# Router capacity-threshold search moved to two passes over 16-bit integer keys, with a retuned lag in the post-attention token pipeline

A Trainium2 kernel in raw Bass, reviewed for correctness before it was run.

## The reference

~~~python
import numpy as np
import jax
import jax.numpy as jnp
def _softmax(x, axis=-1):
    return jax.nn.softmax(x, axis=axis)
def _gelu(x):
    return jax.nn.gelu(x, approximate=True)
def _silu(x):
    return jax.nn.silu(x)
def _sigmoid(x):
    return jax.nn.sigmoid(x)
def _layernorm(x, axis=-1, eps=1e-05):
    m = jnp.mean(x, axis=axis, keepdims=True)
    v = jnp.var(x, axis=axis, keepdims=True)
    return (x - m) / jnp.sqrt(v + eps)
def _scatter_add(tgt, idx, src, axis=0):
    return tgt.at[idx].add(src)
def _segment_sum(src, seg, n):
    return jax.ops.segment_sum(src, seg, n)
kernel_name = 'mk_xattn_ffn_d1_seqx_r4_236a9b'
def setup_inputs(seed: int=0):
    np.random.seed(seed)
    _w = jnp.asarray
    def _rec_inputs():
        import jax
        import jax.numpy as jnp
        _rk = jax.random.key(seed)
        x = -0.0002928 + 1 * jax.random.normal(jax.random.fold_in(_rk, 1), (2, 1024, 256), jnp.float32)
        _lenS = 1024 - jax.random.randint(jax.random.fold_in(_rk, 7), (2,), 0, max(1, 1024 // 4) + 1, jnp.int32)
        _lenS2 = 154 - jax.random.randint(jax.random.fold_in(_rk, 8), (2,), 0, max(1, 154 // 4) + 1, jnp.int32)
        _ctx_1024P = jax.random.normal(jax.random.fold_in(_rk, 11), (2, 16, 256), jnp.float32)
        _ctx_1024c = jax.random.dirichlet(jax.random.fold_in(_rk, 511), 0.3 * jnp.ones((16,), jnp.float32), (2, 154))
        _ctx_1024t = jnp.einsum('bsk,bkd->bsd', _ctx_1024c, _ctx_1024P)
        _ctx_1024t = _ctx_1024t * jax.lax.rsqrt(jnp.mean(jnp.square(_ctx_1024t)) + 1e-12) * 0.953939
        ctx_1024 = 0.000227908 + 0.99994 * (_ctx_1024t + 0.3 * jax.random.normal(jax.random.fold_in(_rk, 611), (2, 154, 256), jnp.float32))
        return (x, ctx_1024)
    x, ctx_1024 = _rec_inputs()
    def _L0_xattn_setup():
        import jax, jax.numpy as jnp
        import numpy as np
        HEADS = 16
        key = jax.random.key(seed)
        ks = jax.random.split(key, 6)
        b, n, m, dim = (2, 512, 128, 256)
        s = dim ** (-0.5)
        return {'x': jax.random.normal(ks[0], (b, n, dim), jnp.float32), 'mem': jax.random.normal(ks[1], (b, m, dim), jnp.float32), 'Wq': jax.random.normal(ks[2], (dim, dim), jnp.float32) * s, 'Wkv': jax.random.normal(ks[3], (dim, 2 * dim), jnp.float32) * s, 'Wout': jax.random.normal(ks[4], (dim, dim), jnp.float32) * s, 'bout': jnp.zeros((dim,), jnp.float32)}
    _L0_xattn_all = _L0_xattn_setup()
    _L0_xattn_in = {k: v for k, v in _L0_xattn_all.items() if k in ('Wq', 'Wkv', 'Wout', 'bout')}
    del _L0_xattn_all
    def _L0_ffn_setup():
        import jax, jax.numpy as jnp
        import numpy as np
        key = jax.random.key(seed)
        k0, k1, k2, k3 = jax.random.split(key, 4)
        B, S, D, F, E = (8, 512, 256, 512, 8)
        x = jax.random.normal(k0, (B, S, D), dtype=jnp.float32)
        Wg = jax.random.normal(k1, (D, E), dtype=jnp.float32) * 0.02
        W1 = jax.random.normal(k2, (E, D, F), dtype=jnp.float32) * 0.02
        W2 = jax.random.normal(k3, (E, F, D), dtype=jnp.float32) * 0.02
        return {'x': x, 'Wg': Wg, 'W1': W1, 'W2': W2}
    _L0_ffn_all = _L0_ffn_setup()
    _L0_ffn_in = {k: v for k, v in _L0_ffn_all.items() if k in ('Wg', 'W1', 'W2')}
    del _L0_ffn_all
    return {'x': x, 'ctx_1024': ctx_1024, 'L0_xattn_Wq': _L0_xattn_in['Wq'], 'L0_xattn_Wkv': _L0_xattn_in['Wkv'], 'L0_xattn_Wout': _L0_xattn_in['Wout'], 'L0_xattn_bout': _L0_xattn_in['bout'], 'L0_ffn_Wg': _L0_ffn_in['Wg'], 'L0_ffn_W1': _L0_ffn_in['W1'], 'L0_ffn_W2': _L0_ffn_in['W2']}
def reference(x, ctx_1024, L0_xattn_Wq, L0_xattn_Wkv, L0_xattn_Wout, L0_xattn_bout, L0_ffn_Wg, L0_ffn_W1, L0_ffn_W2):
    import jax
    import jax.numpy as jnp
    def _L0_xattn_ref(x, mem, Wq, Wkv, Wout, bout):
        import jax, jax.numpy as jnp
        import numpy as np
        HEADS = 16
        b, n, dim = x.shape
        h = HEADS
        d = dim // h
        scale = d ** (-0.5)
        mem_len = mem.shape[1]
        q = x @ Wq
        xc = jnp.concatenate((mem, x), axis=1)
        kv = xc @ Wkv
        k, v = jnp.split(kv, 2, axis=-1)
        def to_heads(t):
            bb, nn, _ = t.shape
            return t.reshape(bb, nn, h, d).transpose(0, 2, 1, 3)
        q, k, v = (to_heads(q), to_heads(k), to_heads(v))
        dots = jnp.einsum('bhid,bhjd->bhij', q, k) * scale
        j = dots.shape[-1]
        i_idx = jnp.arange(n)[:, None]
        j_idx = jnp.arange(j)[None, :]
        mask = j_idx > i_idx + mem_len
        dots = jnp.where(mask[None, None], -jnp.inf, dots)
        attn = jax.nn.softmax(dots, axis=-1)
        out = jnp.einsum('bhij,bhjd->bhid', attn, v)
        out = out.transpose(0, 2, 1, 3).reshape(b, n, dim)
        return out @ Wout + bout
    def _L0_ffn_ref(x, Wg, W1, W2):
        import jax, jax.numpy as jnp
        import numpy as np
        B, S, D = x.shape
        E = Wg.shape[1]
        T = B * S
        cap = max(1, T // E)
        xt = x.reshape(T, D)
        logits = xt @ Wg
        probs = jax.nn.softmax(logits, axis=-1)
        pT = probs.T
        _, top_idx = jax.lax.top_k(pT, cap)
        sel = jnp.zeros((E, T), dtype=bool).at[jnp.arange(E)[:, None], top_idx].set(True)
        masked = jnp.where(sel, pT, -jnp.inf)
        assigned = sel.any(axis=0)
        tok2exp = jnp.where(assigned, jnp.argmax(masked, axis=0), jnp.argmax(pT, axis=0))
        weights = jnp.take_along_axis(probs, tok2exp[:, None], axis=1)[:, 0]
        out = jnp.zeros_like(xt)
        for e in range(E):
            gate = jnp.where(tok2exp == e, weights, 0.0)
            h = jax.nn.gelu(xt @ W1[e], approximate=False) @ W2[e]
            out = out + gate[:, None] * h
        return out.reshape(B, S, D)
    x = x + _L0_xattn_ref(_layernorm(x, axis=-1), ctx_1024, L0_xattn_Wq, L0_xattn_Wkv, L0_xattn_Wout, L0_xattn_bout)
    x = x + _L0_ffn_ref(_layernorm(x, axis=-1), L0_ffn_Wg, L0_ffn_W1, L0_ffn_W2)
    return x
_drawn_inputs = setup_inputs
def setup_inputs(seed=0):
    import zlib
    import numpy as np
    out = dict(_drawn_inputs(seed))
    spreads = {'L0_xattn_bout': (0.0, 0.1)}
    factors = {'L0_ffn_Wg': 4.095, 'L0_ffn_W1': 3.907, 'L0_ffn_W2': 3.83}
    for name, (base, spread) in spreads.items():
        noise = np.random.default_rng([zlib.crc32(name.encode()), seed]).standard_normal(out[name].shape)
        drawn = base * np.exp(spread * noise) if base else spread * noise
        out[name] = jnp.asarray(drawn.astype(out[name].dtype))
    for name, factor in factors.items():
        out[name] = (out[name] * factor).astype(out[name].dtype)
    return out
~~~

## The kernel before

This version passed the check below.

Parts that the change does not touch are left out, as marked.

~~~python
from contextlib import ExitStack
import concourse.bass as bass
from concourse import mybir
F32 = mybir.dt.float32
BF16 = mybir.dt.bfloat16
I32 = mybir.dt.int32
U32 = mybir.dt.uint32
ALU = mybir.AluOpType
ACT = mybir.ActivationFunctionType
AX = mybir.AxisListType
P = 128
NB = 2
S = 1024
M = 154
D = 256
KT = D // P
H = 16
HD = D // H
NG = 4
GH = H // NG
J = M + S
JT = -(-J // P)
JP = JT * P
QT = S // P
T = NB * S
TT = T // P
E = 8
F = 512
FT = F // P
CAP = T // E
NS = (T + E * (P - 1)) // P + 1
SCALE = float(HD) ** -0.5
EPS = 1e-5
NPROD = 6
QPART = [0, 0, 1, 1, 0, 2]
KPART = [0, 1, 0, 1, 2, 0]
LAG = 8
NPIECES = 3
XW = 2 * D
RING = 4
NS = -(-NS // RING) * RING
NS_MOST = (T // P + E // 2) // RING * RING
NOWHERE = 1 << 20
KROWS = NPROD * HD
SROWS = KROWS + 2
VC = 32
SAFE = 40.0
NEG = -1.0e30
def first_query(t):
    return max(0, t * P - M)
STEP_TILES = [[0], [1], [2], [3, 8, 9], [4, 7], [5, 6]]
assert sorted(sum(STEP_TILES, [])) == list(range(JT))
STEPS = []
for _tiles in STEP_TILES:
    _col = first_query(_tiles[0]) if len(_tiles) == 1 else 0
    STEPS.append([])
    for _t in _tiles:
        STEPS[-1].append((_t, first_query(_t), _col))
        _col += S - first_query(_t)
    assert _col <= S
NSTEP = len(STEPS)
def max_pieces(qt):
    width, out = M + P * (qt + 1), []
    while width > 0:
        n = min(512, width)
        out.append((width - n, n))
        width -= n
    return out[::-1]
NPIECE = sum(len(max_pieces(qt)) for qt in range(QT))
# ... lines 70 to 76 left out
def halves(pieces):
    cut = min(range(1, len(pieces)), key=lambda i: abs(sum(p[2] - p[1] for p in pieces[:i]) - sum(p[2] - p[1] for p in pieces[i:])))
    return pieces[:cut], pieces[cut:]
VALUE_PIECES = [halves(sorted(((t, a, z, c0 - q0) for (t, q0, c0) in step for (a, z) in split_at_bank(q0, S)),
                              key=lambda p: -p[1])) for step in STEPS]
def xattn_ffn(nc, x, ctx, Wq, Wkv, Wout, bout, Wg, W1, W2, out, rows_d, qd, kd, force_shift=False):
    es = ExitStack()
    with es:
        def sb(name, shape, dt=F32):
            return es.enter_context(nc.sbuf_tensor(name, shape, dt))
        def sem(name):
            return es.enter_context(nc.semaphore(name))
# ... lines 89 to 92 left out
        VN = NB * JT * D
        v_all = wts[:, E * KT * F + E * FT * D - VN:].rearrange("p (b t n) -> p b t n", b=NB, t=JT)
        E_EARLY = (E * FT * D - VN) // (FT * D)
# ... lines 96 to 109 left out
        c0 += D
        icol = mid[:, c0:c0 + P].bitcast(I32)
        ic2 = mid[:, c0 + P:c0 + 2 * P].bitcast(I32)
        q_st = [sb(f"q_st{i}", [SROWS, GH, S], BF16) for i in range(2)]
        k_st = [sb(f"k_st{i}", [SROWS, GH, JP], BF16) for i in range(2)]
# ... lines 115 to 140 left out
        seen = sb("seen", [P, P])
        irow = sb("irow", [P, 1], I32)
        ir2 = sb("ir2", [P, 1], I32)
        fcol = sb("fcol", [P, P])
        frow = sb("frow", [P, 4])
# ... lines 146 to 151 left out
        bnd = sb("bnd", [P, 8])
        flag = sb("flag", [P, NB], I32)
        bmax = sb("bmax", [P, NB])
        ball = sb("ball", [P, NB])
        ps = es.enter_context(nc.psum_tensor("ps", [P, 4096], F32))
# ... lines 157 to 179 left out
        heads_made = sem("heads_made")
        dve_step = sem("dve_step")
        ve_done = sem("ve_done")
        sqrt_done = sem("sqrt_done")
# ... lines 184 to 224 left out
        pt_ready = sem("pt_ready")
        cnt_done = sem("cnt_done")
        tot_ready = sem("tot_ready")
        sel_done = sem("sel_done")
        selT_ready = sem("selT_ready")
        hot_done = sem("hot_done")
# ... lines 231 to 250 left out
        JOBS = jobs_of(0) + jobs_of(1)
        NBK = 7
        QK = [n for n, j in enumerate(JOBS) if j[0] in "qk"]
        TR = [n for n, j in enumerate(JOBS) if j[0] in "tc"]
        VJ = [n for n, j in enumerate(JOBS) if j[0] == "v"]
        PER_HALF = 5
        PER_B = PER_HALF * KT
        def stores(slot, n):
            return len([i for i in range(n) if i % NPIECES == slot])
        work_at = [0]
        def work(n):
# ... lines 262 to 274 left out
        xt2_sb = piece_f[:, 4 * D:6 * D].rearrange("p (a n) -> p a n", a=2)
        w1c_sb = [piece_f[:, i * KT * F:(i + 1) * KT * F] for i in range(2)]
        TE = TT * E
        route = [[v_st[i][:, :, :, :].rearrange("p t h c -> p (t h c)"), 0] for i in range(2)]
        def rwork(i, n):
            buf, at = route[i]
            route[i][1] += n
            assert route[i][1] <= JT * GH * VC
            return buf[:, at:at + n]
        r_probs = rwork(0, TE)
        r_max = rwork(0, TT)
        r_PT = rwork(0, P)
        r_junk = rwork(0, P)
        r_eq = rwork(0, P)
        r_sel = rwork(0, P)
        r_one = rwork(0, P)
        r_tmp = rwork(0, TE)
        r_hot = rwork(0, TE)
        r_te = rwork(1, TE)
        r_inc = rwork(1, TE)
        r_reset = rwork(1, TE)
        r_exp = rwork(1, NS)
        r_i128 = rwork(1, 16)
        r_e8 = rwork(1, E)
        r_nt = rwork(1, E)
        r_end = rwork(1, E)
        r_pos = rwork(1, TT)
        r_any = rwork(1, TT)
        r_gate = rwork(1, TT)
        r_tx = rwork(1, NS * E)
        r_ge = [rwork(1, P) for _ in range(2)]
        r_hotb = rwork(1, TE // 2).bitcast(BF16)
        r_posi = sb("r_posi", [P, 2, TT], I32)
        r_posf = sb("r_posf", [P, 2, TT])
        tok1 = sb("tok1", [P, TT])
        slot_tok = sb("slot_tok", [P, NS], U32)
        slot_gate = sb("slot_gate", [P, NS])
        nowhere = sb("nowhere", [P, NS])
        more = sb("more", [P, 1], I32)
        take_ix = [sb(f"take_ix{i}", [P, 1], U32) for i in range(RING)]
        give_ix = [sb(f"give_ix{i}", [P, 1], U32) for i in range(RING)]
        zero1 = sb("zero1", [P, 1], U32)
        r_texp = sb("r_texp", [P, NS], I32)
        ROUNDS = 15
        jint = sb("jint", [P, 4], I32)
        digit = sb("digit", [P, ROUNDS, 4], I32)
        cand = sb("cand", [P, 4], I32)
        mstep = sb("mstep", [P, 1], I32)
        ndig = sb("ndig", [P, 4])
        cnt_b = sb("cnt_b", [P, 4], BF16)
        lim = sb("lim", [P, 2])
        warm = sb("warm", [1, 1])
        rec = sb("rec", [P, 2, H])
        tok = sb("tok", [P, TT], I32)
        slot_no = sb("slot_no", [P, NS], I32)
        blk = es.enter_context(nc.Block())
        @blk.sync
        def _(sp):
            xr = x.rearrange("b (t p) d -> p (b t) d", p=P)
            n = TT // 4
            for i in range(4):
                sp.dma_start(xres[:, i * n:(i + 1) * n, :], xr[:, i * n:(i + 1) * n, :]).then_inc(x_in[i], 16)
                if i == 1:
                    sp.dma_start(wq_sb[:, :, :], Wq.rearrange("(k p) n -> p k n", p=P)).then_inc(w_in, 16)
                    sp.dma_start(wkv_sb[:, :, :], Wkv.rearrange("(k p) n -> p k n", p=P)).then_inc(w_in, 16)
            sp.dma_start(wout_sb[:, :, :], Wout.rearrange("(k p) n -> p k n", p=P)).then_inc(w2_small, 16)
            sp.dma_start(wg_sb[:, :, :], Wg.rearrange("(k p) n -> p k n", p=P)).then_inc(w2_small, 16)
            sp.dma_start(bias[:, :], bout.partition_broadcast(P)).then_inc(bias_in, 16)
            def store_pieces(i0, i1):
                for i in range(i0, i1):
                    kind, b, m, n0, w = JOBS[QK[i]]
                    sp.wait_ge(mid_done, i + 1)
                    sp.wait_ge(low_done, i + 1)
                    dst = (qd if kind == "q" else kd)[b, m, :, :, n0:n0 + w]
                    sp.dma_start(dst.rearrange("c p n -> p c n"), piece[:, i % NPIECES, :, 0:w]).then_inc(qk_out[i % NPIECES], 16)
            def stage(pa, b, m):
                for c in range(NPROD):
                    for st, src, part, w in ((q_st, qd, QPART, S), (k_st, kd, KPART, J)):
# ... lines 353 to 402 left out
        def _(pool):
# ... lines 404 to 410 left out
            nc.gpsimd.iota(irow[:, :], pattern=[[0, 1]], base=0, channel_multiplier=1).then_inc(iota_made, 1)
            nc.gpsimd.iota(jint[:, :], pattern=[[1, 4]], base=0, channel_multiplier=0).then_inc(iota_made, 1)
            nc.gpsimd.iota(tok[:, :], pattern=[[P, TT]], base=1, channel_multiplier=1).then_inc(iota_made, 1)
            nc.gpsimd.iota(slot_no[:, :], pattern=[[P, NS]], base=NOWHERE, channel_multiplier=1).then_inc(iota_made, 1)
# ... lines 415 to 435 left out
            pool.wait_ge(tri_made, 1)
            nc.gpsimd.affine_select(out=tri[:, :], in_=tri[:, :], compare_op=ALU.is_ge, fill=NEG,
                                    base=0, pattern=[[-1, P]], channel_multiplier=1).then_inc(tri_made, 1)
            nc.gpsimd.memset(zero1[:, :], 0).then_inc(tri_made, 1)
# ... lines 440 to 442 left out
            def load_v(pa, b, m):
                g = 2 * m + pa
                nc.gpsimd.tensor_copy(v_st[pa][:, :, :, 0:HD],
                                      v_all[:, bass.ds(b, 1), :, bass.ds(g * (GH * HD), GH * HD)]
                                      .rearrange("p b t (h c) -> p (b t) h c", h=GH)).then_inc(v_in, 1)
            for i in range(len(QK)):
                w = JOBS[QK[i]][4]
                if i == PER_B:
                    pool.wait_ge(bias_in, 16)
                    pool.wait_ge(xn_done, TT)
                    for t in range(TT):
                        nc.gpsimd.tensor_tensor(xres[:, t, :], xres[:, t, :], bias, ALU.add).then_inc(biased, 1)
                    pool.wait_ge(vcopy_done, len(VJ) // 2)
                    for pa in range(2):
                        load_v(pa, 0, 0)
# ... lines 458 to 462 left out
            over_partitions(1)
            pool.wait_ge(vcopy_done, len(VJ))
            with pool.Fori(0, NG - 1) as it:
                for pa in range(2):
# ... lines 467 to 471 left out
            def take(u, k, at):
                nc.gpsimd.tensor_tensor(take_ix[u][:, :], slot_tok[:, bass.ds(k, 1)], zero1[:, :], ALU.add).then_inc(took, 1)
                pool.wait_ge(took, at)
                pool.sem_inc(index_there, 1)
# ... lines 476 to 478 left out
            def give(u, k, at):
                pool.wait_ge(fy_done, k + 1 + 2)
                nc.gpsimd.tensor_tensor(give_ix[u][:, :], slot_tok[:, bass.ds(k, 1)], zero1[:, :], ALU.add).then_inc(took, 1)
                pool.wait_ge(took, at)
                pool.sem_inc(index_there, 1)
# ... lines 484 to 511 left out
        def _(act):
# ... lines 513 to 517 left out
            ntr = nqk = 0
            for jn, job in enumerate(JOBS):
                act.wait_ge(proj_ready, jn + 1)
                bk, b = bank(jn % NBK), job[1]
# ... lines 522 to 529 left out
                elif job[0] == "v":
                    nc.scalar.copy(v_all[:, b, job[2]:job[2] + 2, :], bk.rearrange("p (t n) -> p t n", t=2)).then_inc(vcopy_done, 1)
                else:
                    w, sl = job[4], nqk % NPIECES
                    if nqk >= NPIECES:
# ... lines 535 to 551 left out
            with act.Fori(0, NG) as it:
                for pa in range(2):
                    exps(it * 2 + pa)
            for t in range(TT + LAG + 1):
                if t >= 1 and t <= TT:
                    act.wait_ge(ont_ready, t)
# ... lines 558 to 609 left out
        def _(pe):
# ... lines 611 to 621 left out
            for jn, job in enumerate(JOBS):
# ... lines 623 to 652 left out
                else:
                    m, n0, w = job[2:]
                    pe.wait_ge(w_in, 32)
                    pe.wait_ge(tr_done, len(TR) // 2 * (b + 1))
                    for k in range(KT):
                        w_ap = (wq_sb if job[0] == "q" else wkv_sb)[:, k, m * P:(m + 1) * P]
# ... lines 659 to 662 left out
                while normed < len(QK) and QK[normed] <= jn - 2:
# ... lines 664 to 666 left out
                    normed += 1
            pe.wait_ge(vcopy_done, len(VJ))
            pe.wait_ge(lo_done, len(QK))
            pe.wait_ge(norm_done, len(QK))
            pe.wait_ge(low_done, len(QK))
            def scores(pa, s, r, g0):
                pe.wait_ge(exp_done, (g0 * NSTEP + s) * GH + r + 1)
# ... lines 674 to 677 left out
                last.then_inc(st_ready, 1)
            def values(pa, s, g0, half):
                pieces = VALUE_PIECES[s][half]
                if s == 0:
# ... lines 682 to 686 left out
                for (t, a, z, dc) in pieces:
                    for r in range(GH):
                        last = nc.tensor.matmul(o_ps[pa][32 * r:32 * r + 32, a:z], v_st[pa][:, t, r, :],
                                                pbuf[:, s % 2, r, a + dc:z + dc],
                                                start=(t == 0), stop=(t == STEP_TILES[-1][-1]), skip_group_check=True)
                if half == 1:
                    last.then_inc(pv_done, 1)
            def maxima(pa, g0):
# ... lines 695 to 714 left out
                pe.wait_ge(sh_in[pa], g0 // 2 * (16 * GH) + 16 * GH)
            def values_before(half, pa, s, g0, before_g):
                if s > 0:
                    values(pa, s - 1, g0, half)
                elif before_g is not None:
                    values(1 - pa, NSTEP - 1, before_g, half)
            def group(pa, g0, before_g=None):
                pe.wait_ge(qk_in[pa], g0 // 2 * (16 * 2 * NPROD) + 16 * 2 * NPROD)
# ... lines 723 to 737 left out
            group(1, 2 * NG - 1, 2 * NG - 2)
            for half in range(2):
                values(1, NSTEP - 1, 2 * NG - 1, half)
            pe.wait_ge(o_free, 2 * NG + 2)
            pe.wait_ge(w2_small, 32)
# ... lines 743 to 771 left out
            def logits(t):
# ... lines 773 to 776 left out
                last.then_inc(lg_ready, 1)
            for t in range(TT + LAG + 1):
                if t < TT:
                    rows_out(t)
                if 1 <= t <= TT:
                    back(t - 1)
                if 2 <= t <= TT + 1:
                    wout(t - 2)
                if 0 <= t - LAG - 1 < TT:
                    logits(t - LAG - 1)
                if 0 <= t - LAG < TT:
                    xt2(t - LAG)
            pe.wait_ge(probs_done, 1)
            nc.tensor.transpose(bank(0)[:, 0:P], r_probs, ident[:, :]).then_inc(pt_ready, 1)
            for i in range(ROUNDS):
                pe.wait_ge(cnt_done, i + 1)
                nc.tensor.matmul(bank(1)[:, 0:3], same_e[:, :], cnt_b[:, 0:3], start=True, stop=True).then_inc(tot_ready, 1)
            pe.wait_ge(cnt_done, ROUNDS + 1)
            nc.tensor.matmul(bank(1)[:, 0:1], same_e[:, :], cnt_b[:, 0:1], start=True, stop=True)
            nc.tensor.matmul(bank(2)[:, 0:1], prev_e[:, :], cnt_b[:, 1:2], start=True, stop=True).then_inc(tot_ready, 1)
            pe.wait_ge(sel_done, 1)
            nc.tensor.transpose(bank(0)[:, 0:P], r_sel, ident[:, :]).then_inc(selT_ready, 1)
            pe.wait_ge(hot_done, 1)
            nc.tensor.matmul(bank(1)[:, 0:TE], before[:, :], r_hotb, start=True, stop=True)
# ... lines 801 to 836 left out
            def tiles(k, nth, last):
                for u in range(RING):
                    if u + 1 < RING or not last:
                        ffn_w1((u + 1) % 2, k + u + 1)
                    if u + 2 < RING or not last:
                        ffn_xt((u + 2) % RING, k + u + 2, nth if u + 2 < RING else nth + 16)
                    ffn_w2(u % 2, k + u)
            first(0, 16)
# ... lines 845 to 853 left out
        def _(v):
            steps = [0]
            def seq(ins):
                steps[0] += 1
                ins.then_inc(dve_step, 1)
                v.wait_ge(dve_step, steps[0])
            v.sem_inc(o_free, 2)
            v.sem_inc(fy_done, 2)
# ... lines 862 to 864 left out
            def statistics(t, src):
                seq(nc.vector.bn_stats(stats[:, t, :], src))
                nc.vector.bn_aggr(mv[:, t, :], stats[:, t, :]).then_inc(dve_step, 1)
                steps[0] += 1
            def variances(c, done):
                v.wait_ge(dve_step, steps[0])
                nc.vector.tensor_scalar_add(ve[:, 4 * c:4 * c + 4], mv[:, 4 * c:4 * c + 4, 1], EPS).then_inc(done, 1)
            def normalise(c, rooted, src, dst, done):
                a, w = rstd[:, 4 * c:4 * c + 4], nt1[:, 4 * c:4 * c + 4]
                v.wait_ge(rooted, c + 1)
                seq(nc.vector.reciprocal(a, a))
                seq(nc.vector.tensor_tensor(w, a, a, ALU.mult))
                seq(nc.vector.tensor_tensor(w, w, ve[:, 4 * c:4 * c + 4], ALU.mult))
                seq(nc.vector.tensor_scalar(w, w, -0.5, 1.5, ALU.mult, ALU.add))
                seq(nc.vector.tensor_tensor(a, a, w, ALU.mult))
                for t in range(4 * c, 4 * c + 4):
                    nc.vector.tensor_scalar(dst(t), src(t), mv[:, t, 0:1], rstd[:, t:t + 1],
                                            ALU.subtract, ALU.mult).then_inc(done, 1)
            def stats_in(c):
                v.wait_ge(x_in[c], 16)
                for t in range(4 * c, 4 * c + 4):
                    nc.vector.bn_stats(stats[:, t, :], xres[:, t, :]).then_inc(dve_step, 1)
                    steps[0] += 1
                v.wait_ge(dve_step, steps[0])
                for t in range(4 * c, 4 * c + 4):
                    nc.vector.bn_aggr(mv[:, t, :], stats[:, t, :]).then_inc(dve_step, 1)
                    steps[0] += 1
                variances(c, ve_done)
            def rows_in(c):
                normalise(c, sqrt_done, lambda t: xres[:, t, :], lambda t: xn[:, t, :], xn_done)
            stats_in(0)
            stats_in(1)
            rows_in(0)
            rows_in(1)
            v.wait_ge(iota_made, 5)
            def indices(op, val):
                if op is None:
                    seq(nc.vector.tensor_copy(fcol[:, :], icol))
                    seq(nc.vector.tensor_copy(frow[:, 0:1], irow[:, :]))
                else:
                    seq(nc.vector.tensor_scalar(ic2, icol, val, None, op))
                    seq(nc.vector.tensor_scalar(ir2[:, :], irow[:, :], val, None, op))
                    seq(nc.vector.tensor_copy(fcol[:, :], ic2))
                    seq(nc.vector.tensor_copy(frow[:, 0:1], ir2[:, :]))
            indices(ALU.logical_shift_right, 4)
            nc.vector.tensor_scalar(heads[:, :], fcol[:, :], frow[:, 0:1], None, ALU.is_equal).then_inc(heads_made, 1)
            v.wait_ge(heads_made, 1)
            stats_in(2)
            stats_in(3)
            def constants():
                v.wait_ge(ident_made, 2)
                nc.vector.tensor_copy(ident_b[:, :], ident[:, :]).then_inc(pad_done, 1)
                indices(ALU.bitwise_and, E - 1)
                seq(nc.vector.tensor_scalar(same_e[:, :], fcol[:, :], frow[:, 0:1], None, ALU.is_equal))
                indices(ALU.logical_shift_right, 3)
                seq(nc.vector.tensor_scalar(prev_e[:, :], fcol[:, :], frow[:, 0:1], None, ALU.is_gt))
                seq(nc.vector.tensor_tensor(prev_e[:, :], prev_e[:, :], same_e[:, :], ALU.mult))
                indices(None, 0)
                seq(nc.vector.tensor_scalar(before[:, :], fcol[:, :], frow[:, 0:1], None, ALU.is_gt))
                seq(nc.vector.tensor_scalar(seen[:, :], fcol[:, :], frow[:, 0:1], None, ALU.is_ge))
                seq(nc.vector.memset(ones_b[:, :], 1.0))
                for i in range(ROUNDS):
                    seq(nc.vector.tensor_scalar(digit[:, i, :], jint[:, :], 28 - 2 * i, None, ALU.logical_shift_left))
            def norm_max(i):
                v.wait_ge(norm_ready, i + 1)
                nc.vector.reduce_max(n2[:, i:i + 1], bank(7)[:, 0:JOBS[QK[i]][4]], AX.X).then_inc(norm_done, 1)
            def bound(b):
                v.wait_ge(norm_done, PER_B * (b + 1))
                for m in range(KT):
                    o = b * PER_B + m * PER_HALF
                    seq(nc.vector.reduce_max(bnd[:, 0:1], n2[:, o:o + 2], AX.X))
                    seq(nc.vector.reduce_max(bnd[:, 1:2], n2[:, o + 2:o + PER_HALF], AX.X))
                    seq(nc.vector.tensor_tensor(bnd[:, 2 + m:3 + m], bnd[:, 0:1], bnd[:, 1:2], ALU.mult))
                nc.vector.tensor_tensor(bmax[:, b:b + 1], bnd[:, 2:3], bnd[:, 3:4], ALU.max).then_inc(bound_done, 1)
            def set_flag(b):
                v.wait_ge(all_max, b + 1)
                limit = (SAFE / SCALE) ** 2 if not force_shift else -1.0
                nc.vector.tensor_scalar(flag[:, b:b + 1], ball[:, b:b + 1], limit, None, ALU.is_gt).then_inc(flag_done, 1)
            for i in range(len(QK)):
                if i == 1:
                    rows_in(2)
                if i == 3:
                    rows_in(3)
                if i == PER_B:
                    norm_max(i - 1)
                    bound(0)
                    constants()
                kind, b, m, n0, w = JOBS[QK[i]]
                v.wait_ge(hi_done, i + 1)
                v.wait_ge(sq_done, i + 1)
                if i >= 2:
                    v.wait_ge(low_done, i - 1)
                nc.vector.tensor_tensor(rem[:, i % 2, 0:w], bank(QK[i] % NBK)[:, 0:w],
# ... lines 958 to 962 left out
                if i == 2 * PER_B - 2:
                    set_flag(0)
            norm_max(len(QK) - 1)
            bound(1)
            set_flag(1)
            def take_maxima(pa, g0):
                i = 0
                for r in range(GH):
                    for qt in range(QT):
                        for j, (c0, w) in enumerate(max_pieces(qt)):
                            v.wait_ge(mx_ready[pa], (g0 // 2) * (GH * NPIECE) + i + 1)
                            nc.vector.reduce_max(mx[:, r, qt, j:j + 1], o_ps[pa][:, 512 * (i % 2):512 * (i % 2) + w],
# ... lines 975 to 986 left out
            def masks(g0):
                for s in range(1, NSTEP):
                    for r in range(GH):
                        v.wait_ge(exp_done, (g0 * NSTEP + s) * GH + r + 1 + 2)
                        for (t, q0, c0) in STEPS[s]:
# ... lines 992 to 995 left out
                            a = pbuf[:, s % 2, r, c0:c0 + w]
                            last = nc.vector.scalar_tensor_tensor(a, a, 3.0e38, seen[:, off:off + w], ALU.min, ALU.mult)
                        last.then_inc(mask_done, 1)
            def take_outputs(pa, g0):
# ... lines 1000 to 1021 left out
            def normalise_heads(t):
# ... lines 1023 to 1027 left out
                nc.vector.tensor_tensor(on_sb[:, t % 2, :].rearrange("p (h c) -> p h c", c=HD), src[:, :, 0:HD],
                                        rec[:, t % 2, :, None].broadcast_to([P, H, HD]), ALU.mult).then_inc(on_done, 1)
            for t in range(TT + 2):
                if t < TT:
                    normalise_heads(t)
                u = t - 2
                if u >= 0:
                    v.wait_ge(wo_ready, u + 1)
                    nc.vector.tensor_tensor(rows[:, u, D:2 * D], xres[:, u, :], bank(4 + u % 2)[:, 0:D], ALU.add).then_inc(x1_done, 1)
                    v.wait_ge(x1_done, u + 1)
                    statistics(u, rows[:, u, D:2 * D])
                    if u % 4 == 3:
                        variances(u // 4, ve2_done)
                if u % 4 == 0 and u >= 4:
                    normalise(u // 4 - 1, sqrt2_done, lambda i: rows[:, i, D:2 * D], lambda i: rows[:, i, 0:D], xn2_done)
            normalise(TT // 4 - 1, sqrt2_done, lambda i: rows[:, i, D:2 * D], lambda i: rows[:, i, 0:D], xn2_done)
            seq(nc.vector.tensor_copy(tok1[:, :], tok[:, :]))
            seq(nc.vector.tensor_copy(nowhere[:, :], slot_no[:, :]))
            seq(nc.vector.memset(r_one, 1.0))
            rs3 = r_reset.rearrange("p (e t) -> p e t", e=E)
            seq(nc.vector.memset(r_reset, 1.0))
            seq(nc.vector.memset(rs3[:, :, 0:1], 0.0))
            seq(nc.vector.tensor_scalar(r_e8, fcol[:, 0:E], -1.0, float(E), ALU.mult, ALU.add))
            seq(nc.vector.tensor_scalar(r_i128, fcol[:, 0:16], float(P), None, ALU.mult))
            seq(nc.vector.tensor_copy(cand[:, :], digit[:, 0, :]))
            v.wait_ge(lg_ready, TT)
            lg = bank(7)[:, 0:TE].rearrange("p (t e) -> p t e", e=E)
            pr = r_probs.rearrange("p (t e) -> p t e", e=E)
            seq(nc.vector.reduce_max(r_max, lg, AX.X))
            nc.vector.tensor_tensor(pr, lg, r_max[:, :, None].broadcast_to([P, TT, E]), ALU.subtract).then_inc(lsub_done, 1)
            v.wait_ge(lexp_done, 1)
            seq(nc.vector.reduce_sum(r_max, pr, AX.X))
            seq(nc.vector.reciprocal(r_max, r_max))
            nc.vector.tensor_tensor(pr, pr, r_max[:, :, None].broadcast_to([P, TT, E]), ALU.mult).then_inc(probs_done, 1)
            v.wait_ge(pt_ready, 1)
            seq(nc.vector.tensor_copy(r_PT, bank(0)[:, 0:P]))
            for i in range(ROUNDS):
                for j in range(1, 4):
                    last = nc.vector.tensor_scalar((r_ge + [r_junk])[j - 1], r_PT, cand[:, j:j + 1].bitcast(F32), 0.0, ALU.is_ge, ALU.add,
                                                   accum_out=cnt_b[:, j - 1:j])
                last.then_inc(cnt_done, 1)
                v.wait_ge(tot_ready, i + 1)
                seq(nc.vector.tensor_scalar(ndig[:, 0:3], bank(1)[:, 0:3], float(CAP) - 0.5, 0.0, ALU.is_ge, ALU.add,
                                            accum_out=ndig[:, 3:4]))
                seq(nc.vector.tensor_scalar(mstep[:, :], ndig[:, 3:4], float(1 << (28 - 2 * i)), None, ALU.mult))
                seq(nc.vector.tensor_tensor(cand[:, 0:1], cand[:, 0:1], mstep[:, :], ALU.bitwise_or))
                if i < ROUNDS - 1:
                    seq(nc.vector.tensor_tensor(cand[:, 1:4], digit[:, i + 1, 1:4], cand[:, 0:1].broadcast_to([P, 3]), ALU.bitwise_or))
            thr = cand[:, 0:1].bitcast(F32)
            seq(nc.vector.tensor_scalar(r_junk, r_PT, thr, 0.0, ALU.is_gt, ALU.add, accum_out=cnt_b[:, 0:1]))
            nc.vector.tensor_scalar(r_eq, r_PT, thr, 0.0, ALU.is_equal, ALU.add, accum_out=cnt_b[:, 1:2]).then_inc(cnt_done, 1)
            v.wait_ge(cnt_done, ROUNDS + 1)
            seq(nc.vector.tensor_tensor_scan(r_junk, r_one, r_eq, 0.0, ALU.mult, ALU.add))
            v.wait_ge(tot_ready, ROUNDS + 1)
            seq(nc.vector.tensor_copy(lim[:, 1:2], bank(2)[:, 0:1]))
            seq(nc.vector.tensor_scalar(lim[:, 0:1], bank(1)[:, 0:1], -1.0, float(CAP), ALU.mult, ALU.add))
            seq(nc.vector.tensor_tensor(lim[:, 0:1], lim[:, 0:1], lim[:, 1:2], ALU.subtract))
            seq(nc.vector.scalar_tensor_tensor(r_eq, r_junk, lim[:, 0:1], r_eq, ALU.is_le, ALU.mult))
            nc.vector.scalar_tensor_tensor(r_sel, r_PT, thr, r_eq, ALU.is_gt, ALU.add).then_inc(sel_done, 1)
            v.wait_ge(selT_ready, 1)
            t3 = r_tmp.rearrange("p (t e) -> p t e", e=E)
            h3 = r_hot.rearrange("p (t e) -> p t e", e=E)
            seq(nc.vector.tensor_copy(r_tmp, bank(0)[:, 0:P]))
            seq(nc.vector.reduce_max(r_any, t3, AX.X))
            seq(nc.vector.tensor_scalar(r_any, r_any, -1.0, 1.0, ALU.mult, ALU.add))
            seq(nc.vector.tensor_tensor(t3, t3, r_any[:, :, None].broadcast_to([P, TT, E]), ALU.add))
            seq(nc.vector.tensor_tensor(h3, t3, pr, ALU.mult))
            seq(nc.vector.scalar_tensor_tensor(r_hot, r_tmp, -1.0, r_hot, ALU.add, ALU.add))
            seq(nc.vector.reduce_max(r_gate, h3, AX.X))
            seq(nc.vector.tensor_tensor(h3, h3, r_gate[:, :, None].broadcast_to([P, TT, E]), ALU.is_equal))
            seq(nc.vector.tensor_tensor(h3, h3, r_e8[:, None, :].broadcast_to([P, TT, E]), ALU.mult))
            seq(nc.vector.reduce_max(r_any, h3, AX.X))
            seq(nc.vector.tensor_tensor(h3, h3, r_any[:, :, None].broadcast_to([P, TT, E]), ALU.is_equal))
            nc.vector.tensor_copy(r_hotb, r_hot).then_inc(hot_done, 1)
            v.wait_ge(hot_done, 1)
            v.wait_ge(rank_ready, 1)
            te3 = r_te.rearrange("p (e t) -> p e t", e=E)
            in3 = r_inc.rearrange("p (e t) -> p e t", e=E)
            seq(nc.vector.tensor_copy(te3, bank(2)[:, 0:TE].rearrange("p (t e) -> p e t", e=E)))
            seq(nc.vector.tensor_tensor_scan(r_inc, r_reset, r_te, 0.0, ALU.mult, ALU.add))
            jk = r_junk.rearrange("p (e t) -> p e t", e=E)
            seq(nc.vector.tensor_tensor(jk, in3[:, :, TT - 1:TT].broadcast_to([P, E, TT]),
                                        r_i128[:, None, :].broadcast_to([P, E, TT]), ALU.is_gt))
            seq(nc.vector.reduce_sum(r_nt, jk, AX.X))
            seq(nc.vector.tensor_tensor_scan(r_end, r_one[:, 0:E], r_nt, 0.0, ALU.mult, ALU.add))
            seq(nc.vector.tensor_tensor(r_nt, r_end, r_nt, ALU.subtract))
            seq(nc.vector.tensor_scalar(r_nt, r_nt, float(P), None, ALU.mult))
            seq(nc.vector.tensor_tensor(in3, in3, te3, ALU.subtract))
            seq(nc.vector.tensor_tensor(in3, in3, r_nt[:, :, None].broadcast_to([P, E, TT]), ALU.add))
            seq(nc.vector.tensor_tensor(t3, bank(1)[:, 0:TE].rearrange("p (t e) -> p t e", e=E),
                                        r_inc.rearrange("p (e t) -> p t e", e=E), ALU.add))
            seq(nc.vector.tensor_tensor(t3, t3, h3, ALU.mult))
            seq(nc.vector.reduce_sum(r_pos, t3, AX.X))
            seq(nc.vector.tensor_copy(r_posi[:, 0, :], r_pos))
            seq(nc.vector.tensor_scalar(r_posi[:, 1, :], r_posi[:, 0, :], P.bit_length() - 1, None, ALU.logical_shift_right))
            seq(nc.vector.tensor_scalar(r_posi[:, 0, :], r_posi[:, 0, :], P - 1, None, ALU.bitwise_and))
            seq(nc.vector.tensor_copy(r_posf[:, :, :], r_posi[:, :, :]))
            seq(nc.vector.tensor_tensor(of_tile, r_posf[:, 1, :, None].broadcast_to([P, TT, NS]),
                                        fcol[:, None, 0:NS].broadcast_to([P, TT, NS]), ALU.is_equal))
            seq(nc.vector.tensor_tensor(hv[:, :, 0, :], of_tile, tok1[:, :, None].broadcast_to([P, TT, NS]), ALU.mult))
            seq(nc.vector.tensor_tensor(hv[:, :, 1, :], of_tile, r_gate[:, :, None].broadcast_to([P, TT, NS]), ALU.mult))
            for t in range(TT):
                if t >= RING:
                    v.wait_ge(slots_ready, t - RING + 1)
                nc.vector.tensor_scalar(in_tile[t % RING], fcol[:, :], r_posf[:, 0, t:t + 1], None, ALU.is_equal).then_inc(tile_made, 1)
            tx = r_tx.rearrange("p (j e) -> p j e", e=E)
            seq(nc.vector.tensor_tensor(tx, r_end[:, None, :].broadcast_to([P, NS, E]),
                                        fcol[:, 0:NS, None].broadcast_to([P, NS, E]), ALU.is_le))
            seq(nc.vector.reduce_sum(r_exp, tx, AX.X))
            nc.vector.tensor_scalar(r_texp[:, :], r_exp, float(E - 1), None, ALU.min).then_inc(texp_done, 1)
            nc.vector.tensor_scalar(more[:, :], r_end[:, E - 1:E], float(NS_MOST), None, ALU.is_gt).then_inc(texp_done, 1)
            v.wait_ge(slots_ready, TT)
            nc.vector.tensor_copy(slot_gate[:, :], bank(3)[:, NS:2 * NS]).then_inc(idx_done, 1)
            seq(nc.vector.scalar_tensor_tensor(nowhere[:, :], bank(3)[:, 0:NS], 0.0, nowhere[:, :], ALU.is_equal, ALU.mult))
            nc.vector.scalar_tensor_tensor(slot_tok[:, :], bank(3)[:, 0:NS], -1.0, nowhere[:, :], ALU.add, ALU.add).then_inc(idx_done, 1)
            def ffn_y(u, k, nth, left):
                v.wait_ge(fy_ready, k + 1 + 2)
# ... lines 1145 to 1147 left out
                nc.vector.scalar_tensor_tensor(y_sb[u], bank(6 + u % 2)[:, 0:D], slot_gate[:, bass.ds(k, 1)], xs_sb[u][:, D:XW],
                                               ALU.mult, ALU.add).then_inc(fy_done, 1)
            for u in range(RING):
                ffn_y(u, u, 16, None)
# ... lines 1152 to 1160 left out
_INS = ["x", "ctx_1024", "L0_xattn_Wq", "L0_xattn_Wkv", "L0_xattn_Wout", "L0_xattn_bout",
        "L0_ffn_Wg", "L0_ffn_W1", "L0_ffn_W2"]
_OUTS = [((NB, S, D), "float32")]
_SCRATCH = [("token_rows", (T, XW), F32),
            ("q_cut", (NB, KT, 3, P, S), BF16),
            ("k_cut", (NB, KT, 3, P, J), BF16)]
def kernel(**inputs):
# ... lines 1168 to 1172 left out
    for name in _INS:
        a = _np.ascontiguousarray(inputs[name])
        arrays[f"in_{name}"] = a
        args.append(nc.dram_tensor(f"in_{name}", a.shape, mybir.dt.from_np(a.dtype), kind="ExternalInput").ap())
    for i, (shape, dtype) in enumerate(_OUTS):
        args.append(nc.dram_tensor(f"out_{i}", shape, mybir.dt.from_np(_np.dtype(dtype)), kind="ExternalOutput").ap())
    for name, shape, dtype in _SCRATCH:
        args.append(nc.dram_tensor(name, shape, dtype, kind="Internal").ap())
# ... lines 1181 to 1184 left out
~~~

## The change

The change speeds up the per-expert top-CAP threshold search. It splits the 30 significant bits of each probability into a 16-bit key and a 14-bit key, so the counting passes stream uint16 data, and it keeps candidates as exact small fp32 integers. The next round's candidates are prepared in `nxt` while TensorE sums the counts, which leaves two dependent vector steps after each matmul. `LAG` goes from 8 to 5 so that the second-layernorm transposes and router logits follow the output projection more closely and the loop's tail is shorter.

~~~diff
--- before.py
+++ after.py
@@ -4,8 +4,9 @@
 F32 = mybir.dt.float32
 BF16 = mybir.dt.bfloat16
 I32 = mybir.dt.int32
 U32 = mybir.dt.uint32
+U16 = mybir.dt.uint16
 ALU = mybir.AluOpType
 ACT = mybir.ActivationFunctionType
 AX = mybir.AxisListType
 P = 128
@@ -33,9 +34,9 @@
 EPS = 1e-5
 NPROD = 6
 QPART = [0, 0, 1, 1, 0, 2]
 KPART = [0, 1, 0, 1, 2, 0]
-LAG = 8
+LAG = 5
 NPIECES = 3
 XW = 2 * D
 RING = 4
 NS = -(-NS // RING) * RING
@@ -301,9 +302,12 @@
         r_pos = rwork(1, TT)
         r_any = rwork(1, TT)
         r_gate = rwork(1, TT)
         r_tx = rwork(1, NS * E)
-        r_ge = [rwork(1, P) for _ in range(2)]
+        r_ge = [rwork(1, P // 2).bitcast(U16) for _ in range(3)]
+        r_key = [rwork(0, P // 2).bitcast(U16) for _ in range(2)]
+        r_low = rwork(1, P)
+        r_int = rwork(1, P).bitcast(I32)
         r_hotb = rwork(1, TE // 2).bitcast(BF16)
         r_posi = sb("r_posi", [P, 2, TT], I32)
         r_posf = sb("r_posf", [P, 2, TT])
         tok1 = sb("tok1", [P, TT])
@@ -314,13 +318,15 @@
         take_ix = [sb(f"take_ix{i}", [P, 1], U32) for i in range(RING)]
         give_ix = [sb(f"give_ix{i}", [P, 1], U32) for i in range(RING)]
         zero1 = sb("zero1", [P, 1], U32)
         r_texp = sb("r_texp", [P, NS], I32)
-        ROUNDS = 15
+        LOW = 14
+        SHIFTS = [list(range(14, -1, -2)), list(range(LOW - 2, -1, -2))]
+        ROUNDS = len(SHIFTS[0]) + len(SHIFTS[1])
         jint = sb("jint", [P, 4], I32)
-        digit = sb("digit", [P, ROUNDS, 4], I32)
-        cand = sb("cand", [P, 4], I32)
-        mstep = sb("mstep", [P, 1], I32)
+        digit = sb("digit", [P, ROUNDS, 4])
+        cand = sb("cand", [P, 4])
+        nxt = sb("nxt", [P, 4])
         ndig = sb("ndig", [P, 4])
         cnt_b = sb("cnt_b", [P, 4], BF16)
         lim = sb("lim", [P, 2])
         warm = sb("warm", [1, 1])
@@ -922,10 +928,10 @@
                 indices(None, 0)
                 seq(nc.vector.tensor_scalar(before[:, :], fcol[:, :], frow[:, 0:1], None, ALU.is_gt))
                 seq(nc.vector.tensor_scalar(seen[:, :], fcol[:, :], frow[:, 0:1], None, ALU.is_ge))
                 seq(nc.vector.memset(ones_b[:, :], 1.0))
-                for i in range(ROUNDS):
-                    seq(nc.vector.tensor_scalar(digit[:, i, :], jint[:, :], 28 - 2 * i, None, ALU.logical_shift_left))
+                for i, sh in enumerate(SHIFTS[0] + SHIFTS[1]):
+                    seq(nc.vector.tensor_scalar(digit[:, i, :], jint[:, :], float(1 << sh), None, ALU.mult))
             def norm_max(i):
                 v.wait_ge(norm_ready, i + 1)
                 nc.vector.reduce_max(n2[:, i:i + 1], bank(7)[:, 0:JOBS[QK[i]][4]], AX.X).then_inc(norm_done, 1)
             def bound(b):
@@ -1060,31 +1066,48 @@
             seq(nc.vector.reciprocal(r_max, r_max))
             nc.vector.tensor_tensor(pr, pr, r_max[:, :, None].broadcast_to([P, TT, E]), ALU.mult).then_inc(probs_done, 1)
             v.wait_ge(pt_ready, 1)
             seq(nc.vector.tensor_copy(r_PT, bank(0)[:, 0:P]))
-            for i in range(ROUNDS):
-                for j in range(1, 4):
-                    last = nc.vector.tensor_scalar((r_ge + [r_junk])[j - 1], r_PT, cand[:, j:j + 1].bitcast(F32), 0.0, ALU.is_ge, ALU.add,
-                                                   accum_out=cnt_b[:, j - 1:j])
-                last.then_inc(cnt_done, 1)
-                v.wait_ge(tot_ready, i + 1)
-                seq(nc.vector.tensor_scalar(ndig[:, 0:3], bank(1)[:, 0:3], float(CAP) - 0.5, 0.0, ALU.is_ge, ALU.add,
-                                            accum_out=ndig[:, 3:4]))
-                seq(nc.vector.tensor_scalar(mstep[:, :], ndig[:, 3:4], float(1 << (28 - 2 * i)), None, ALU.mult))
-                seq(nc.vector.tensor_tensor(cand[:, 0:1], cand[:, 0:1], mstep[:, :], ALU.bitwise_or))
-                if i < ROUNDS - 1:
-                    seq(nc.vector.tensor_tensor(cand[:, 1:4], digit[:, i + 1, 1:4], cand[:, 0:1].broadcast_to([P, 3]), ALU.bitwise_or))
-            thr = cand[:, 0:1].bitcast(F32)
-            seq(nc.vector.tensor_scalar(r_junk, r_PT, thr, 0.0, ALU.is_gt, ALU.add, accum_out=cnt_b[:, 0:1]))
-            nc.vector.tensor_scalar(r_eq, r_PT, thr, 0.0, ALU.is_equal, ALU.add, accum_out=cnt_b[:, 1:2]).then_inc(cnt_done, 1)
+            bits = r_PT.bitcast(I32)
+            seq(nc.vector.tensor_scalar(r_int, bits, LOW, None, ALU.logical_shift_right))
+            seq(nc.vector.tensor_copy(r_key[0], r_int))
+            i = 0
+            for half, shifts in enumerate(SHIFTS):
+                if half == 1:
+                    seq(nc.vector.scalar_tensor_tensor(r_eq, r_key[0], cand[:, 0:1], r_low, ALU.is_equal, ALU.mult))
+                    seq(nc.vector.tensor_scalar(r_sel, r_key[0], cand[:, 0:1], float((1 << LOW) + 1), ALU.is_gt, ALU.mult))
+                    seq(nc.vector.tensor_tensor(r_key[1], r_sel, r_eq, ALU.add))
+                    seq(nc.vector.tensor_scalar(cand[:, :], digit[:, i, :], 1.0, None, ALU.add))
+                for n, sh in enumerate(shifts):
+                    for j in range(1, 4):
+                        last = nc.vector.tensor_scalar(r_ge[j - 1], r_key[half], cand[:, j:j + 1], 0.0, ALU.is_ge, ALU.add,
+                                                       accum_out=cnt_b[:, j - 1:j])
+                    last.then_inc(cnt_done, 1)
+                    if i == 0:
+                        seq(nc.vector.tensor_scalar(r_int, bits, (1 << LOW) - 1, None, ALU.bitwise_and))
+                        seq(nc.vector.tensor_scalar(r_low, r_int, 1.0, None, ALU.add))
+                    more_bits = n + 1 < len(shifts)
+                    if more_bits:
+                        nc.vector.tensor_scalar(nxt[:, :], digit[:, i + 1, :], cand[:, 0:1], None, ALU.add).then_inc(dve_step, 1)
+                        steps[0] += 1
+                    v.wait_ge(tot_ready, i + 1)
+                    seq(nc.vector.tensor_scalar(ndig[:, 0:3], bank(1)[:, 0:3], float(CAP) - 0.5, 0.0, ALU.is_ge, ALU.add,
+                                                accum_out=ndig[:, 3:4]))
+                    c = 4 if more_bits else 1
+                    seq(nc.vector.scalar_tensor_tensor(cand[:, 0:c], ndig[:, 3:4].broadcast_to([P, c]), float(1 << sh),
+                                                       (nxt if more_bits else cand)[:, 0:c], ALU.mult, ALU.add))
+                    i += 1
+            thr = cand[:, 0:1]
+            seq(nc.vector.tensor_scalar(r_junk, r_key[1], thr, 0.0, ALU.is_gt, ALU.add, accum_out=cnt_b[:, 0:1]))
+            nc.vector.tensor_scalar(r_eq, r_key[1], thr, 0.0, ALU.is_equal, ALU.add, accum_out=cnt_b[:, 1:2]).then_inc(cnt_done, 1)
             v.wait_ge(cnt_done, ROUNDS + 1)
             seq(nc.vector.tensor_tensor_scan(r_junk, r_one, r_eq, 0.0, ALU.mult, ALU.add))
             v.wait_ge(tot_ready, ROUNDS + 1)
             seq(nc.vector.tensor_copy(lim[:, 1:2], bank(2)[:, 0:1]))
             seq(nc.vector.tensor_scalar(lim[:, 0:1], bank(1)[:, 0:1], -1.0, float(CAP), ALU.mult, ALU.add))
             seq(nc.vector.tensor_tensor(lim[:, 0:1], lim[:, 0:1], lim[:, 1:2], ALU.subtract))
             seq(nc.vector.scalar_tensor_tensor(r_eq, r_junk, lim[:, 0:1], r_eq, ALU.is_le, ALU.mult))
-            nc.vector.scalar_tensor_tensor(r_sel, r_PT, thr, r_eq, ALU.is_gt, ALU.add).then_inc(sel_done, 1)
+            nc.vector.scalar_tensor_tensor(r_sel, r_key[1], thr, r_eq, ALU.is_gt, ALU.add).then_inc(sel_done, 1)
             v.wait_ge(selT_ready, 1)
             t3 = r_tmp.rearrange("p (t e) -> p t e", e=E)
             h3 = r_hot.rearrange("p (t e) -> p t e", e=E)
             seq(nc.vector.tensor_copy(r_tmp, bank(0)[:, 0:P]))
~~~

## The check

The check is the build for the chip, then a run in the instruction-level simulator with its race detector on. The run must end, and the outputs must be finite and agree with the reference within bounds. The ways it can end:

A. it passes
B. a data race: two accesses to the same memory (SBUF, PSUM or DRAM) that nothing orders, a PSUM bank conflict among them
C. a semaphore race: a wait that different increments can meet, or an increment or clear that is not ordered with a wait and can change what the wait sees
D. deadlock or hang: instructions wait on each other for ever, whether the build finds the cycle, the simulator stops, or the run times out
E. NaN or inf turns up in an output or on the way
F. wrong values: finite, but they differ from the reference by more than the check allows
G. a read of memory that was never written or still holds another tile's data, or an access out of bounds
H. the build refuses the kernel: no space, an operand or instruction that the hardware rules do not allow, or a check of the builder such as low-precision accumulation
I. the chip stops the program with an error

## The review, before the run

**Pipeline lag (highest risk).** `LAG` sets when TensorE issues `xt2(t - LAG)` and `logits(t - LAG - 1)`. In its step t, TensorE runs `rows_out(t)`, `back(t - 1)`, `wout(t - 2)`, `logits`, then `xt2(t - LAG)`, all in program order.

The body of `xt2` is not shown. It must transpose the normalised rows `rows[:, i, 0:D]`, because `lg` goes straight from `bank(7)` into the softmax with no later normalisation. It therefore has to wait, through `xn2_done` or something after it, for VectorE's second layernorm.

VectorE normalises four tiles at a time: `if u % 4 == 0 and u >= 4: normalise(u // 4 - 1, ...)`, with `u = t - 2`. Tiles 0 to 3 are normalised at u = 4, which is VectorE step t = 6. Two things come first in that step:
- `normalise_heads(6)` consumes the output of `rows_out(6)`, which TensorE issues at its step 6.
- `v.wait_ge(wo_ready, u + 1)` asks for 5, which is reached by `wout(4)`, also at TensorE step 6.

With `LAG = 5`, `xt2(0)` stands at the end of TensorE step 5, when only `rows_out(0..5)` and `wout(0..3)` have been issued and `wo_ready` stands at 4. TensorE waits for `normalise(0)`. VectorE waits for `rows_out(6)`, and after it `wout(4)`, both behind `xt2(0)` in TensorE's queue. That is a cycle.

With `LAG = 8`, `xt2(0)` came after `wout(6)` and the cycle did not exist. `LAG = 6` would be the smallest value this order allows, since `wout(4)` precedes `xt2(0)` in step 6. ScalarE cannot break the cycle: the variances of tiles 0 to 3 are ready at u = 3, but VectorE issues `normalise(0)` only after the u = 4 work.

**Router scratch.** Each `route` buffer holds 10·4·32 = 1280 fp32 words.
- Side 0 was 1040 and gains 128 for `r_key`, making 1168.
- Side 1 ends at 1200, with three 64-word `r_ge`, `r_low`, `r_int` and `r_hotb`.
- Both pass the assertion. Dropping `mstep` and adding `nxt` costs 12 bytes per partition.

**Search numerics.** Probabilities are at most 1.0, so bits >> 14 is at most 0xFE00 and fits uint16. The shifts 14..0 and 12..0 give 8 + 7 = 15 rounds, the same `ROUNDS` as before. The second key is 0 below the chosen prefix, low + 1 (1..16384) on it and 16385 above it. Candidates start at 1 and reach 16384. All values are exact in fp32, and the per-partition counts of at most 128 are exact in bf16. Equality of the second key with `thr` is equality of the full bit pattern, so the tie handling is unchanged.

**Candidate updates.** `nxt = digit[i + 1] + cand[0]`, then `cand = ndig·2^sh + nxt`, gives the new base and its three probes. The last round of each half uses `c = 1` and updates only the base. The second half reloads all four columns from `digit[:, i, :] + 1`.

**Ordering in the search.**
- The `nxt` write increments `dve_step` and `steps`; the following `seq` on `ndig` waits for it before `nxt` is read.
- `cand` is overwritten only after `tot_ready`, which follows that round's counts.
- `r_int` is reused only after its `seq` copy into `r_key[0]`.
- `cnt_done` rises once per round plus once at the end, and `tot_ready` matches at `ROUNDS + 1`.

**Operand rules.** Shifts and masks run int32 to int32. Arithmetic uses fp32 scalars with uint16 streams, which VectorE converts to fp32. The mixed dtypes leave a small chance of a builder refusal.

The place that deserves the least trust is `LAG = 5` against the four-tile normalisation.

Chances: A 6%, B 2%, C 1%, D 85%, E 0.5%, F 2%, G 0.5%, H 2.5%, I 0.5%.

Forecast: D.

## The result

The version deadlocked.

~~~text
DeadlockException: Deadlock detected!
simulate(): machine quiescent with 18 timeline(s) still parked — deadlock:
  core 0 I-1313: parked on SemWait { wait: SyncWait { sync_type: semaphore, id: 176, ant_name: Some("xt2_ready"), wait_mode: sem_ge_imm, wait_value: Some(1), wait_reg: None }, receive_overhead_ns: 8 }
  core 0 I-1315: parked on DeviceAcquire { device: Engine { engine: Activation, component: WAIT_STAGE }, role: OTHER, parts: DeviceParts { mask: 65535, mode: 0 } }
  core 0 I-377: parked on SemWait { wait: SyncWait { sync_type: semaphore, id: 175, ant_name: Some("xn2_done"), wait_mode: sem_ge_imm, wait_value: Some(4), wait_reg: None }, receive_overhead_ns: 0 }
  core 0 I-3988: parked on DeviceAcquire { device: Engine { engine: PE, component: WAIT_STAGE }, role: OTHER, parts: DeviceParts { mask: 65535, mode: 0 } }
  core 0 I-3988: parked on SemWait { wait: SyncWait { sync_type: semaphore, id: 175, ant_name: Some("xn2_done"), wait_mode: sem_ge_imm, wait_value: Some(1), wait_reg: None }, receive_overhead_ns: 29 }
  core 0 I-3989: parked on DeviceAcquire { device: Engine { engine: PE, component: WAIT_STAGE }, role: OTHER, parts: DeviceParts { mask: 65535, mode: 0 } }
  core 0 I-3991: parked on DeviceAcquire { device: Engine { engine: PE, component: WAIT_STAGE }, role: OTHER, parts: DeviceParts { mask: 65535, mode: 0 } }
  core 0 I-3992: parked on DeviceAcquire { device: Engine { engine: PE, component: WAIT_STAGE }, role: OTHER, parts: DeviceParts { mask: 65535, mode: 0 } }
  core 0 I-3993: parked on DeviceAcquire { device: Engine { engine: PE, component: WAIT_STAGE }, role: OTHER, parts: DeviceParts { mask: 65535, mode: 0 } }
  core 0 I-3994: parked on DeviceAcquire { device: Engine { engine: PE, component: WAIT_STAGE }, role: OTHER, parts: DeviceParts { mask: 65535, mode: 0 } }
  core 0 I-3996: parked on DeviceAcquire { device: Engine { engine: PE, component: WAIT_STAGE }, role: OTHER, parts: DeviceParts { mask: 65535, mode: 0 } }
  core 0 I-560: parked on SemWait { wait: SyncWait { sync_type: semaphore, id: 192, ant_name: Some("idx_done"), wait_mode: sem_ge_imm, wait_value: Some(2), wait_reg: None }, receive_overhead_ns: 8 }
  core 0 I-6785: parked on SemWait { wait: SyncWait { sync_type: semaphore, id: 167, ant_name: Some("ot_ready"), wait_mode: sem_ge_imm, wait_value: Some(7), wait_reg: None }, receive_overhead_ns: 11 }
  Core 0: DVE waits for PE, PE waits for DVE.
  The program has branches, so an instruction said to be still to come may never run.
[cut]
~~~

## The repair

A later version passed the same check. Against the failing version:

~~~diff
--- before.py
+++ after.py
@@ -29,19 +29,19 @@
 F = 512
 FT = F // P
 CAP = T // E
 NS = (T + E * (P - 1)) // P + 1
 SCALE = float(HD) ** -0.5
 EPS = 1e-5
 NPROD = 6
 QPART = [0, 0, 1, 1, 0, 2]
 KPART = [0, 1, 0, 1, 2, 0]
-LAG = 5
+LAG = 6
 NPIECES = 3
 XW = 2 * D
 RING = 4
 NS = -(-NS // RING) * RING
 NS_MOST = (T // P + E // 2) // RING * RING
 NOWHERE = 1 << 20
 KROWS = NPROD * HD
 SROWS = KROWS + 2
 VC = 32
~~~

## Why

The fault is `LAG = 5`. It moves a TensorE wait ahead of TensorE work that VectorE needs before it can satisfy that wait.

**TensorE order.** Each step of its loop `for t in range(TT + LAG + 1):` issues `rows_out(t)`, `back(t - 1)`, `wout(t - 2)`, `logits(t - LAG - 1)` and last `xt2(t - LAG)`. With `LAG = 5`, `xt2(0)` is the last item of step 5. `rows_out(6)` is the first item of step 6, so it stands behind `xt2(0)`.

**VectorE order.** Its loop starts each step below `TT` with `normalise_heads(t)` and then handles `u = t - 2`. Its last part is `if u % 4 == 0 and u >= 4:` followed by `normalise(u // 4 - 1, sqrt2_done, ...)`, which raises `xn2_done`. The first such call is at u = 4, which is step 6. So `normalise(0)` stands behind `normalise_heads(6)` and behind `v.wait_ge(wo_ready, u + 1)` with value 5.

**The cycle.** `xt2(0)` waits for `xn2_done` to reach 1, and in VectorE's order `normalise(0)` is the first call that raises it. `normalise(0)` stands behind `normalise_heads(6)`, which needs `rows_out(6)`. That in turn stands behind `xt2(0)`.

The tool shows both ends. I-3988, listed with the PE wait stage, is parked on "xn2_done" with value 1. I-6785 is parked on "ot_ready" with value 7, the count that a seventh `rows_out`, number 6, would bring. The summary reads "DVE waits for PE, PE waits for DVE."

The bodies of `rows_out`, `xt2` and the first part of `normalise_heads` are left out, and the engine of I-6785 is not printed. Those links are therefore read from names and counts. The waits on "xt2_ready" 1 and "xn2_done" 4 ask for results of `xt2(0)` and `normalise(0)`. The wait on "idx_done" 2 asks for increments that VectorE issues long after this loop.

**General arithmetic.** For groups c = 0, 1 and 2, `normalise(c)` falls in VectorE step 4c + 6, while `xt2(4c)` falls in TensorE step 4c + LAG. A lag of 5 is one step short for each, and the run stops at the first. Group 3 is normalised after VectorE's last step, 17, and at lag 5 `xt2(12)` stands in TensorE step 17 after `wout(15)`. The shown order alone would let that group through (not run).

**The repair.** It changes one line, `LAG = 5` to `LAG = 6`. `xt2(0)` now ends TensorE step 6, after `rows_out(6)` and `wout(4)`. These are the TensorE calls that, as far as the shown code goes, VectorE's step 6 waits for before `normalise(0)`. Groups 1 and 2 keep the same phase, with `xt2(4)` in step 10 after `rows_out(10)` and `wout(8)`. This cures the fault: the cycle is gone from the program order, and the later version passed the same check. The version before the change, with `LAG = 8`, passed too.

The threshold search has no part in the fault. The uint16 keys, `nxt`, `SHIFTS` and the scratch layout are untouched by the repair and passed with it. On VectorE the search rounds come after this loop, so the failing run never reached them.

**Not settled.** The position of ScalarE's square root and copies in its own loop is not shown. The pass at lag 6 shows only that they do not block there. Whether a lag of 5 could be kept by issuing `normalise` earlier in VectorE's loop was not run.

## On a chip

The kernel would hang on a chip as well. The code puts each engine's wait ahead of the work the other needs, and the TensorE page of the Trainium skill says MATMULs stay in program order and VectorE's queue is strict FIFO, so none of the awaited work steps past the waits. The skill's page on debugging hangs lists an unsatisfiable set of semaphore waits as a cause of kernel hangs.

## The review in hindsight

The forecast was right. The deciding step was to place both engines' calls by step number: `xt2(0)` "stands at the end of TensorE step 5", while `normalise(0)` belongs to VectorE step 6, behind `normalise_heads(6)` and the wait for `wo_ready` 5.

The body of `xt2` was left out. The review inferred its wait on `xn2_done` from the softmax reading `bank(7)` with no later normalisation, and the tool's "xn2_done" 1 bears that out. Of the two holds it named, the run stopped at the first, the need for `rows_out(6)`, seen as "ot_ready" 7.

It also gave 6 as the smallest lag the order allows, and the repair at 6 passed. The closing of the search code held as well, since the repaired version keeps all of it.

## What to carry to other kernels

When a lag between engines' software pipelines is shortened, write out for each engine the step in which the producer and the consumer are issued, with their place inside the step. If one engine works in groups, such as a normalisation every four tiles, test the lag against the first tile of a group, which has the least slack. A wait must not stand in its queue ahead of anything the awaited work needs; here 5 deadlocked, and 6 and 8 passed.
